# A change to a kernel

A Trainium2 kernel in Tile. Each change is traced through the code before it is run; then its result is given, and at the end why.

## The inputs

From the reference program:

~~~python
kernel_name = 'mk_xattn_ffn_d1_seqx_r4_2eec75'
~~~

The reference program's inputs, by name, type and shape:

~~~text
x: float32 [32, 128, 512]
ctx_2048: float32 [32, 128, 512]
L0_xattn_Wq: float32 [128, 128]
L0_xattn_bq: float32 [128]
L0_xattn_Wk: float32 [128, 128]
L0_xattn_bk: float32 [128]
L0_xattn_Wv: float32 [128, 128]
L0_xattn_bv: float32 [128]
L0_xattn_Wo: float32 [128, 128]
L0_xattn_bo: float32 [128]
L0_ffn_w_gate: float32 [2048, 512]
L0_ffn_w_up: float32 [2048, 512]
L0_ffn_w_down: float32 [512, 2048]
~~~

## The kernel

This version passes the check below.

~~~python
import heapq
from contextlib import ExitStack
import numpy as np
import concourse.bass as bass
import concourse.tile as tile
from concourse import mybir
from concourse._compat import with_exitstack
F32 = mybir.dt.float32
FR = mybir.dt.float32r
BF = mybir.dt.bfloat16
F8 = mybir.dt.float8e4
AF = mybir.ActivationFunctionType
ALU = mybir.AluOpType
AX = mybir.AxisListType
PSUM = bass.MemoryType.PSUM
DRAM = bass.MemoryType.DRAM
MAGIC = 12582912.0
EPS = 1e-5
def run_timeline(tc, phases):
    heap = []
    for k, (t0, t1, n, g, pr, nm, bs) in enumerate(phases):
        heapq.heappush(heap, (t0 + 0.5 * (t1 - t0) / n, k, 0))
    while heap:
        _, k, i = heapq.heappop(heap)
        t0, t1, n, g, pr, nm, bs = phases[k]
        LOG.append((tc.nc.next_id(), (nm, bs)))
        if pr:
            with tc.high_priority(offset=pr):
                r = next(g, heap)
        else:
            r = next(g, heap)
        if r is not heap:
            i += 1
            heapq.heappush(heap, (t0 + (i + 0.5) * (t1 - t0) / n, k, i))
LOG = []
CFG = {
    "load": (-2.6, -2.5, 0),
    "a": (-2.0, -1.3, 0),
    "st": (-1.25, -1.2, 0),
    "m": (-0.85, -0.35, 0),
    "e": (0.0, 0.5, 0),
    "o": (1.0, 1.6, 0),
    "gate": (1.65, 1.9, 0),
    "up": (1.9, 2.1, 0),
    "bfly": (2.05, 2.75, 0),
    "had": (2.75, 3.1, 0),
    "down": (3.15, 3.6, 0),
    "w": (-2.5, 0.0, 0),
}
@with_exitstack
def xattn_ffn(
    ctx: ExitStack,
    tc: tile.TileContext,
    x: bass.AP,
    cx: bass.AP,
    wq: bass.AP,
    wk: bass.AP,
    wvt: bass.AP,
    wv: bass.AP,
    wot: bass.AP,
    brp: bass.AP,
    bvo: bass.AP,
    wgt: bass.AP,
    wut: bass.AP,
    wdt: bass.AP,
    cosb: bass.AP,
    sinb: bass.AP,
    had: bass.AP,
    eye: bass.AP,
    out: bass.AP,
):
    nc = tc.nc
    NB, C, T = x.shape
    NI = wgt.shape[1] // 128
    const = ctx.enter_context(tc.tile_pool(name="const", bufs=1))
    wts = ctx.enter_context(tc.tile_pool(name="wts", bufs=1))
    xp = ctx.enter_context(tc.tile_pool(name="xp", bufs=2))
    rp = ctx.enter_context(tc.tile_pool(name="rp", bufs=1))
    sp = ctx.enter_context(tc.tile_pool(name="sp", bufs=4))
    pp = ctx.enter_context(tc.tile_pool(name="pp", bufs=7))
    op = ctx.enter_context(tc.tile_pool(name="op", bufs=1))
    sm = ctx.enter_context(tc.tile_pool(name="sm", bufs=2))
    fp = ctx.enter_context(tc.tile_pool(name="fp", bufs=1))
    ch = ctx.enter_context(tc.tile_pool(name="ch", bufs=2))
    x1p = ctx.enter_context(tc.tile_pool(name="x1p", bufs=4))
    dr = ctx.enter_context(tc.tile_pool(name="dr", bufs=3, space=DRAM))
    ps_s = ctx.enter_context(tc.tile_pool(name="ps_s", bufs=2, space=PSUM))
    ps_t = ctx.enter_context(tc.tile_pool(name="ps_t", bufs=2, space=PSUM))
    ps_a = ctx.enter_context(tc.tile_pool(name="ps_a", bufs=1, space=PSUM))
    ps_f = ctx.enter_context(tc.tile_pool(name="ps_f", bufs=2, space=PSUM))
    ps_m = ctx.enter_context(tc.tile_pool(name="ps_m", bufs=1, space=PSUM))
    def load(ap, shape, name, dt=F32):
        t = const.tile(shape, dt, name=name)
        nc.sync.dma_start(out=t, in_=ap)
        return t
    WQ = load(wq, [128, 128], "WQ")
    WK = load(wk, [128, 128], "WK")
    WVT = load(wvt, [128, 128], "WVT")
    BRP = load(brp, [128, 2], "BRP")
    COS = load(cosb, [128, T], "COS")
    SIN = load(sinb, [128, T], "SIN")
    EYE = load(eye, [128, 128], "EYE")
    MEPS = const.tile([128, 1], F32, name="MEPS")
    nc.vector.memset(MEPS, EPS)
    MHALF = const.tile([128, 1], F32, name="MHALF")
    nc.vector.memset(MHALF, -0.5)
    ones = const.tile([128, 128], F32, name="ones")
    nc.vector.memset(ones, 1.0)
    vas = []
    kss = []
    mts = []
    for i in range(3):
        va = const.tile([128, 4, 8, 32], F32, name=f"va{i}")
        nc.gpsimd.memset(va[:, :, :, 16:32], 1.0)
        vas.append(va)
    for i in range(2):
        mt = const.tile([128, 128], FR, name=f"mt{i}")
        nc.vector.memset(mt.bitcast(F32), 0.0)
        mts.append(mt)
    n1 = ch.tile([128, T], FR, name="hi")
    nc.vector.memset(n1[0:2].bitcast(F32), -1.0)
    for i in range(4):
        ks = sp.tile([128, 2, T], FR, name="ks")
        kss.append(ks)
        for e in range(2):
            for t in range(2):
                nc.sync.dma_start(out=ks[64 * e + 48 : 64 * e + 50, t, :].bitcast(F32), in_=n1[0:2].bitcast(F32))
    WOT = load(wot, [128, 128], "WOT")
    WVO = load(wv, [128, 128], "WVO")
    BVO = load(bvo, [128, 2], "BVO")
    HADF = load(had, [128, 128], "HADF")
    HAD = const.tile([128, 128], FR, name="HAD")
    nc.vector.tensor_copy(HAD, HADF)
    MAG = const.tile([128, 1], F32, name="MAG")
    nc.vector.memset(MAG, MAGIC)
    BO = const.tile([128, 1], F32, name="BO")
    pb = ps_m.tile([128, 512], F32, name="pm")
    nc.tensor.matmul(pb[:, 0:1], WOT, BVO[:, 0:1], start=True, stop=True)
    nc.vector.tensor_tensor(BO, pb[:, 0:1], BVO[:, 1:2], ALU.add)
    WGQ = wts.tile([128, 4, NI * 128], F8, name="WGQ")
    WUQ = wts.tile([128, 4, NI * 128], F8, name="WUQ")
    WDQ = wts.tile([128, NI, 512], F8, name="WDQ")
    SW = const.tile([128, 3], F32, name="SW")
    def ph_weights():
        acc = const.tile([128, 12], F32, name="acc")
        srcs = [
            (wgt.rearrange("(k p) i -> k p i", p=128), WGQ),
            (wut.rearrange("(k p) i -> k p i", p=128), WUQ),
            (wdt.rearrange("(k j p) i -> k p j i", p=128, j=4), WDQ.rearrange("p (k j) i -> p k (j i)", k=4)),
        ]
        n = 0
        for ps in range(2):
            for m, (src, dst) in enumerate(srcs):
                for k in range(4):
                    w = fp.tile([128, 2048], F32, name=("z0", "z1", "z0", "y")[n % 4], bufs=(2, 1, 2, 1)[n % 4])
                    n += 1
                    wv_ = w.rearrange("p (j i) -> p j i", j=4) if m == 2 else w
                    nc.sync.dma_start(out=wv_, in_=src[k])
                    if ps == 0:
                        nc.vector.tensor_reduce(
                            acc[:, 4 * m + k : 4 * m + k + 1], w, AX.X, ALU.add, apply_absolute_value=True
                        )
                    else:
                        nc.vector.tensor_scalar(w, w, SC[:, m : m + 1], MAGIC, ALU.mult, ALU.add)
                        nc.vector.tensor_scalar(w, w, -MAGIC, 1.0, ALU.add, ALU.min)
                        nc.vector.tensor_scalar(dst[:, k, :], w, -1.0, None, ALU.max, saturate=False)
                    yield
            if ps == 0:
                pw = ps_m.tile([128, 512], F32, name="pm")
                nc.tensor.matmul(pw[:, 0:12], ones, acc, start=True, stop=True)
                done.add(("w",))
                SC = const.tile([128, 3], F32, name="SC")
                nc.vector.tensor_reduce(
                    SW, pw[:, 0:12].rearrange("p (m c) -> p m c", c=4), AX.X, ALU.add
                )
                nc.vector.tensor_scalar(SW, SW, 1.0 / (NI * 128 * 512), EPS, ALU.mult, ALU.max)
                nc.vector.reciprocal(SC, SW)
                yield
    done = set()
    def need(*k):
        assert k in done, k
    st = [dict() for _ in range(NB)]
    def rstd_of(mv):
        r = sm.tile([128, 1], F32, name="rstd")
        nc.vector.tensor_tensor(r, mv[:, 1:2], MEPS, ALU.add)
        r2 = sm.tile([128, 1], F32, name="rstd2")
        nc.gpsimd.tensor_tensor(r2, r, MHALF, ALU.pow)
        return r2
    def stats(src):
        bs = sm.tile([128, 6], F32, name="bs")
        nc.vector.bn_stats(bs, src)
        mv = sm.tile([128, 2], F32, name="mv")
        nc.vector.bn_aggr(mv, bs)
        return mv
    def ph_load(b):
        s = st[b]
        s["x"] = xp.tile([128, T], F32, name="xt")
        nc.sync.dma_start(out=s["x"], in_=x[b])
        s["c"] = xp.tile([128, T], F32, name="ct")
        nc.sync.dma_start(out=s["c"], in_=cx[b])
    def proj(p, r, ct, ln):
        for dh in range(2):
            w = bass.ds(64 * r + 32 * dh, 32)
            nc.tensor.matmul(p[64 * dh + 32 : 64 * dh + 64, :], WK[:, w], ct, start=True, stop=True)
            nc.tensor.matmul(p[64 * dh : 64 * dh + 32, :], WQ[:, w], ln, start=True, stop=True)
    def ph_a(b):
        s = st[b]
        xt, ct = s["x"], s["c"]
        mv = stats(xt)
        r = rstd_of(mv)
        ln = xp.tile([128, T], F32, name="ln", bufs=1)
        nc.vector.tensor_scalar(ln, xt, mv[:, 0:1], r, ALU.subtract, ALU.mult)
        yield
        pr = ps_m.tile([128, 512], F32, name="pm")
        proj(pr, 0, ct, ln)
        R = rp.tile([128, T], F32, name="R")
        nc.scalar.activation(R, pr, AF.Identity, bias=BRP[:, 0:1])
        RR = rp.tile([128, T], F32, name="RR")
        nc.sync.dma_start(out=RR[0:64, :], in_=R[64:128, :])
        nc.sync.dma_start(out=RR[64:128, :], in_=R[0:64, :])
        yield
        X = rp.tile([128, 4, T], FR, name="X")
        pq = ps_m.tile([128, 512], F32, name="pm")
        proj(pq, 1, ct, ln)
        nc.scalar.activation(X[:, 1, :], pq, AF.Identity, bias=BRP[:, 1:2])
        nc.vector.scalar_tensor_tensor(
            X[:, 3, :], pq, BRP[:, 1:2], X[:, 1, :].bitcast(F32), ALU.add, ALU.subtract
        )
        yield
        pv = ps_m.tile([128, 512], F32, name="pm")
        for kt in range(4):
            nc.tensor.matmul(
                pv[:, bass.ts(kt, 128)], ct[:, bass.ts(kt, 128)], WVT, start=True, stop=True
            )
        if b >= 3:
            need("e", 2 * b - 5)
        nc.scalar.copy(
            vas[b % 3].rearrange("p k h d -> p (k h) d")[:, :, 0:16],
            pv.rearrange("p (kh d) -> p kh d", d=16),
        )
        yield
        nc.gpsimd.tensor_tensor(R, R, COS, ALU.mult)
        nc.gpsimd.tensor_tensor(RR, RR, SIN, ALU.mult)
        nc.gpsimd.tensor_tensor(R, R, RR, ALU.add)
        yield
        nc.scalar.copy(X[:, 0, :], R)
        nc.gpsimd.tensor_tensor(X[:, 2, :], R, X[:, 0, :].bitcast(F32), ALU.subtract)
        yield
        xd = dr.tile([8, 128, T], FR, name="xd")
        xf = X.bitcast(F32)
        xo = xd.bitcast(F32).rearrange("c p f -> p c f")
        nc.sync.dma_start(out=xo[:, 4:6], in_=xf[:, 0:2])
        nc.sync.dma_start(out=xo[:, 6:8], in_=xf[:, 0:2])
        nc.sync.dma_start(out=xo[:, 0:4], in_=xf)
        s["xd"] = xd
        done.add(("a", b))
    def ph_st(u):
        b, hf = divmod(u, 2)
        s = st[b]
        need("a", b)
        if u >= 4:
            need("e", u - 4)
        qs = sp.tile([128, 2, T], FR, name="qs")
        ks = kss[u % 4]
        s["qs", hf], s["ks", hf] = qs, ks
        v = s["xd"].bitcast(F32).rearrange("c (h s u d t e) f -> s e u (c h) d t f", h=2, s=2, d=4, u=2, e=2)
        for e in range(2):
            o = 64 * e
            nc.sync.dma_start(out=qs[o : o + 48].bitcast(F32), in_=v[0, e, hf, 0:12])
            nc.sync.dma_start(out=ks[o : o + 48].bitcast(F32), in_=v[1, e, hf, 4:16])
        yield
    def ph_m(u):
        b, hf = divmod(u, 2)
        s = st[b]
        qs, ks = s["qs", hf], s["ks", hf]
        M = sm.tile([128, 16], F32, name="M")
        for qt in range(4):
            for t in range(2):
                for e in range(2):
                    c = 4 * (2 * t + e) + qt
                    o = 64 * e
                    p = ps_s.tile([128, 512], F32, name="pS")
                    nc.tensor.matmul(
                        p, qs[o : o + 48, t, bass.ts(qt, 128)], ks[o : o + 48, t, :], start=True, stop=True
                    )
                    nc.vector.tensor_reduce(M[:, c : c + 1], p, AX.X, ALU.max)
                yield
        mt = mts[u % 2]
        nc.vector.tensor_copy(mt[:, 0:16], M)
        nc.vector.tensor_tensor(mt[:, 16:32], M, mt[:, 0:16].bitcast(F32), ALU.subtract)
        pm = ps_m.tile([128, 512], F32, name="pm")
        nc.tensor.transpose(pm[:, 0:128], mt.bitcast(F32), EYE)
        mT = sm.tile([32, 128], FR, name="mT")
        nc.scalar.copy(mT, pm[0:32, 0:128])
        md = dr.tile([2, 4, 512], FR, name="md")
        nc.sync.dma_start(out=md.bitcast(F32).rearrange("l h (q f) -> (l h q) f", f=128), in_=mT.bitcast(F32))
        mv = md.bitcast(F32).rearrange("l (t e) f -> e l t f", e=2)
        for e in range(2):
            nc.sync.dma_start(out=qs[64 * e + 48 : 64 * e + 50].bitcast(F32), in_=mv[e])
        done.add(("m", u))
        yield
    def ph_e(u):
        b, hf = divmod(u, 2)
        s = st[b]
        qs, ks = s["qs", hf], s["ks", hf]
        va = vas[b % 3]
        need("m", u)
        if hf == 0:
            s["ud"] = dr.tile([2, 128, T], F32, name="ud")
        ud = s["ud"]
        av = ps_a.tile([128, 512], F32, name="pav")
        for kt in range(4):
            Ps = []
            for i in range(4):
                t, o = i // 2, 64 * (i % 2)
                p = ps_t.tile([128, 512], F32, name="pT")
                nc.tensor.matmul(
                    p, ks[o : o + 50, t, bass.ts(kt, 128)], qs[o : o + 50, t, :], start=True, stop=True
                )
                P = pp.tile([128, T], F32, name="P")
                nc.scalar.activation(P, p, AF.Exp, scale=0.25)
                Ps.append(P)
                yield
            for i in range(4):
                w = va[:, kt, 4 * hf + i, :]
                nc.tensor.matmul(av[32 * i : 32 * i + 32, :], w, Ps[i], start=(kt == 0), stop=(kt == 3))
        U = op.tile([128, T], F32, name="U", bufs=2)
        nc.scalar.copy(U, av)
        nc.sync.dma_start(out=ud[hf], in_=U)
        done.add(("e", u))
        yield
    def ph_o(b):
        s = st[b]
        ud = s["ud"].rearrange("g (p r) f -> (g p) r f", r=32)
        need("e", 2 * b + 1)
        N = op.tile([128, T], F32, name="N")
        xr = op.tile([128, T], F32, name="xr")
        nc.sync.dma_start(out=xr, in_=x[b])
        nc.sync.dma_start(out=N, in_=ud[:, 0:16])
        sc = sm.tile([128, 32], F32, name="sc")
        nc.sync.dma_start(out=sc, in_=ud[:, 16, :].rearrange("h (c f) -> h c f", f=32))
        yield
        rc = sm.tile([128, 32], F32, name="rc")
        nc.vector.reciprocal(rc, sc)
        rd = dr.tile([8, T], F32, name="rd")
        nc.sync.dma_start(out=rd.rearrange("h (c f) -> (h c) f", f=32), in_=rc)
        RB = op.tile([128, T], F32, name="RB")
        nc.sync.dma_start(out=RB, in_=rd[:, None, :].to_broadcast([8, 16, T]))
        yield
        nc.gpsimd.tensor_tensor(N, N, RB, ALU.mult)
        po = ps_m.tile([128, 512], F32, name="pm")
        nc.tensor.matmul(po, WOT, N, start=True, stop=True)
        x1 = x1p.tile([128, T], F32, name="x1")
        nc.vector.scalar_tensor_tensor(x1, po, BO, xr, ALU.add, ALU.add)
        s["x1"] = x1
        yield
        mv = stats(x1)
        r = rstd_of(mv)
        l2 = xp.tile([128, T], F32, name="l2", bufs=1)
        nc.vector.tensor_scalar(l2, x1, mv[:, 0:1], r, ALU.subtract, ALU.mult)
        ax = sm.tile([128, 1], F32, name="ax")
        nc.vector.tensor_reduce(ax, l2, AX.X, ALU.max, apply_absolute_value=True)
        nc.vector.tensor_scalar(ax, ax, EPS, 1.0 / 128.0, ALU.max, ALU.mult)
        sx = sm.tile([128, 1], F32, name="sx")
        nc.vector.reciprocal(sx, ax)
        yield
        tk = sm.tile([128, 1], F32, name="tk", bufs=4)
        nc.vector.tensor_scalar(tk, ax, SW[:, 0:1], None, ALU.mult)
        cu = sm.tile([128, 1], F32, name="cu", bufs=4)
        s["tk"], s["cu"] = tk, cu
        nc.vector.tensor_scalar(cu, ax, SW[:, 1:2], (1.0 / np.sqrt(NI * 128)).item(), ALU.mult, ALU.mult)
        nc.vector.tensor_scalar(l2, l2, sx, MAGIC, ALU.mult, ALU.add)
        xq = xp.tile([128, T], BF, name="xq", bufs=1)
        nc.vector.tensor_scalar(xq, l2, -MAGIC, 127.0, ALU.add, ALU.min)
        yield
        xqT = fp.tile([128, 4, 128], BF, name="xqT", bufs=2)
        s["xqT"] = xqT
        nc.sync.dma_start_transpose(out=xqT, in_=xq)
        done.add(("o", b))
        yield
    def ffn_mm(p, xqT, W, c):
        for k in range(4):
            nc.tensor.matmul(p, xqT[:, k, :], W[:, k, bass.ts(c, 512)], start=(k == 0), stop=(k == 3))
    def ph_gate(b):
        s = st[b]
        need("o", b)
        need("w")
        xqT = s["xqT"]
        z = fp.tile([128, 2048], F32, name="z0", bufs=2)
        s["z"] = z
        ps = []
        for c in range(2):
            ps.append(ps_f.tile([128, 512], F32, name="pf"))
            ffn_mm(ps[c], xqT, WGQ, c)
            yield
        for c in range(4):
            if 0 < c < 3:
                ps.append(ps_f.tile([128, 512], F32, name="pf"))
                ffn_mm(ps[c + 1], xqT, WGQ, c + 1)
            nc.scalar.activation(z[:, bass.ts(c, 512)], ps[c], AF.Silu, scale=s["tk"])
        done.add(("gate", b))
        yield
    def ph_up(b):
        s = st[b]
        need("gate", b)
        xqT, z = s["xqT"], s["z"]
        for c in (0, 2, 1, 3):
            p = ps_f.tile([128, 512], F32, name="pf")
            ffn_mm(p, xqT, WUQ, c)
            zc = z[:, bass.ts(c, 512)]
            nc.vector.tensor_tensor(zc, zc, p, ALU.mult)
            done.add(("up", b, c))
            yield
    def ph_bfly(b):
        s = st[b]
        z0 = s["z"]
        z1 = fp.tile([128, 2048], F32, name="z1")
        src, dst = z0, z1
        for i, w in enumerate((1024, 512, 256, 128)):
            n = 1024 // w
            a = src.rearrange("p (n x w) -> p n x w", x=2, w=w)
            d = dst.rearrange("p (n x w) -> p n x w", x=2, w=w)
            for hf in range(2):
                if n == 1:
                    need("up", b, hf)
                    need("up", b, hf + 2)
                    u = (slice(None), 0, slice(None), slice(512 * hf, 512 * hf + 512))
                else:
                    u = (slice(None), slice(n // 2 * hf, n // 2 * hf + n // 2), slice(None), slice(None))
                av, dv = a[u], d[u]
                ix = lambda v, k: v[:, k] if n == 1 else v[:, :, k]
                nc.gpsimd.tensor_tensor(ix(dv, 0), ix(av, 0), ix(av, 1), ALU.add)
                yield
                nc.gpsimd.tensor_tensor(ix(dv, 1), ix(av, 0), ix(av, 1), ALU.subtract)
                if (i, hf) == (3, 1):
                    done.add(("bfly", b))
                yield
            src, dst = dst, src
    def ph_had(b):
        s = st[b]
        z = s["z"]
        need("bfly", b)
        y = fp.tile([128, 2048], F32, name="y")
        s["y"] = y
        ya = sm.tile([128, 2], F32, name="ya")
        for c in range(4):
            p = ps_f.tile([128, 4, 128], F32, name="pf")
            for i in range(4):
                nc.tensor.transpose(p[:, i, :], z[:, bass.ts(4 * c + i, 128)], EYE)
            hi = ch.tile([128, 4, 128], FR, name="hi")
            nc.scalar.copy(hi, p)
            lo = ch.tile([128, 4, 128], FR, name="lo")
            nc.vector.tensor_tensor(lo, p, hi.bitcast(F32), ALU.subtract)
            yield
            p = ps_f.tile([128, 4, 128], F32, name="pf")
            for i in range(4):
                nc.tensor.matmul(p[:, i, :], hi[:, i, :], HAD, start=True, stop=False)
                nc.tensor.matmul(p[:, i, :], lo[:, i, :], HAD, start=False, stop=True)
            nc.scalar.copy(y[:, bass.ts(c, 512)], p.rearrange("p i f -> p (i f)"))
            if c % 2 == 1:
                nc.vector.tensor_reduce(
                    ya[:, c // 2 : c // 2 + 1], y[:, bass.ts(c // 2, 1024)], AX.X, ALU.max, apply_absolute_value=True
                )
            yield
        yc = sm.tile([128, 1], F32, name="yc")
        yr = sm.tile([128, 1], F32, name="yr")
        nc.vector.tensor_tensor(yc, ya[:, 0:1], ya[:, 1:2], ALU.max)
        nc.vector.tensor_scalar(yc, yc, s["cu"], EPS, ALU.mult, ALU.max)
        nc.vector.tensor_scalar(yc, yc, 1.0 / 128.0, None, ALU.mult)
        nc.vector.reciprocal(yr, yc)
        nc.vector.tensor_scalar(yc, yc, SW[:, 2:3], None, ALU.mult)
        nc.vector.tensor_scalar(yr, yr, s["cu"], None, ALU.mult)
        s["yc"], s["yr"] = yc, yr
        done.add(("had", b))
        yield
    def ph_down(b):
        s = st[b]
        need("had", b)
        y, yc, yr = s["y"], s["yc"], s["yr"]
        yq = fp.tile([128, 2048], BF, name="yq")
        for hf in range(2):
            w = bass.ts(hf, 1024)
            nc.scalar.activation(y[:, w], y[:, w], AF.Identity, scale=yr, bias=MAG)
            nc.vector.tensor_scalar(yq[:, w], y[:, w], -MAGIC, 127.0, ALU.add, ALU.min)
            yield
        yT = fp.tile([128, NI, 128], BF, name="yT")
        nc.sync.dma_start_transpose(out=yT, in_=yq)
        yield
        yield
        p = ps_f.tile([128, 512], F32, name="pf")
        for j in range(NI):
            nc.tensor.matmul(p, yT[:, j, :], WDQ[:, j, :], start=(j == 0), stop=(j == NI - 1))
            if j % 8 == 7:
                yield
        ot = op.tile([128, T], F32, name="ot")
        nc.vector.scalar_tensor_tensor(ot, p, yc, s["x1"], ALU.mult, ALU.add)
        nc.sync.dma_start(out=out[b], in_=ot)
        yield
    def gen_load(b):
        ph_load(b)
        yield
    ph = []
    def add(name, base, n, g):
        t0, t1, pr = CFG[name]
        ph.append((base + t0, base + t1, n, g, pr, name, base))
    for b in range(NB):
        add("load", b, 1, gen_load(b))
        add("a", b, 6, ph_a(b))
        for hf in range(2):
            u = 2 * b + hf
            h = b + 0.5 * hf
            add("st", h, 1, ph_st(u))
            add("m", h, 5, ph_m(u))
            add("e", h, 17, ph_e(u))
        add("o", b, 7, ph_o(b))
        add("gate", b, 3, ph_gate(b))
        add("up", b, 4, ph_up(b))
        add("bfly", b, 16, ph_bfly(b))
        add("had", b, 9, ph_had(b))
        add("down", b, 7, ph_down(b))
    add("w", 0, 25, ph_weights())
    run_timeline(tc, ph)
_INS = ["x", "cx", "wq", "wk", "wvt", "wv", "wot", "brp", "bvo", "wgt", "wut", "wdt",
        "cosb", "sinb", "had", "eye"]
def _layout(i):
    f = np.float32
    a = {k: np.asarray(v) for k, v in i.items()}
    T = a["x"].shape[2]
    def rows(w, d0):
        w = w.reshape(2, 4, 16, -1)[:, :, d0 : d0 + 8].reshape(2, 4, 2, 4, -1)
        return w.transpose(2, 0, 3, 1, 4).reshape(64, -1)
    r = {"x": a["x"], "cx": a["ctx_2048"]}
    for n in "qk":
        w = a["L0_xattn_W" + n]
        r["w" + n] = np.concatenate([rows(w, 0), rows(w, 8)]).T
    bq, bk = a["L0_xattn_bq"], a["L0_xattn_bk"]
    b = [np.stack([rows(z, d).reshape(2, 32) for z in (bq, bk)], 1).reshape(128) for d in (0, 8)]
    r["brp"] = np.stack(b, 1)
    r["wvt"] = a["L0_xattn_Wv"].T
    r["wv"] = a["L0_xattn_Wv"]
    r["wot"] = a["L0_xattn_Wo"].T
    r["bvo"] = np.stack([a["L0_xattn_bv"], a["L0_xattn_bo"]], 1)
    r["wgt"] = a["L0_ffn_w_gate"].T
    r["wut"] = a["L0_ffn_w_up"].T
    r["wdt"] = a["L0_ffn_w_down"].T
    theta = (f(1.0) / f(10000.0) ** (np.arange(0, 8, 2, dtype=f) / f(8))).astype(f)
    ang = np.arange(T, dtype=f)[None, :] * theta[:, None]
    co, si = np.cos(ang).astype(f), np.sin(ang).astype(f)
    c8 = np.tile(np.repeat(co, 4, 0), (2, 1))
    s8 = np.tile(np.repeat(si, 4, 0), (2, 1))
    r["cosb"] = np.tile(c8, (4, 1))
    r["sinb"] = np.concatenate([-s8, -s8, s8, s8], 0)
    h = np.ones((1, 1), f)
    while h.shape[0] < 128:
        h = np.block([[h, h], [h, -h]])
    r["had"] = h
    r["eye"] = np.eye(128, dtype=f)
    return {k: np.ascontiguousarray(r[k], dtype=f) for k in _INS}
def kernel(**inputs):
    import concourse.bacc as _bacc
    import concourse.tile as _tile
    from concourse.bass_utils import run_bass_kernel_spmd as _run
    arrays = _layout(inputs)
    nc = _bacc.Bacc("TRN2", target_bir_lowering=False, num_devices=1)
    args = [nc.dram_tensor(k, v.shape, F32, kind="ExternalInput").ap() for k, v in arrays.items()]
    args.append(nc.dram_tensor("out", arrays["x"].shape, F32, kind="ExternalOutput").ap())
    with _tile.TileContext(nc) as tc:
        xattn_ffn(tc, *args)
    r = _run(nc, [arrays], core_ids=[0])
    return r.results[0]["out"]
~~~

## The check

Each version is built for the chip and then run in the instruction-level simulator with its race detector on. The run must end, and the outputs must be finite and agree with the reference within bounds. A version can fail by a data race, a semaphore race, a deadlock, NaN or inf, wrong values, a read of memory that it has not written, or a refusal by the build. The simulator fills memory that was never written with NaN and refuses most reads of bytes that still belong to an earlier tile. Tile gives a tile its slot at its first write; tiles of one tag take their slots in the order in which the code first writes them, while other ready work may be reordered; a deadlock over slots is found when the kernel is built. The race detector takes semaphore waits and drains, with what follows from them, as order. Queue order serves between TensorE's matmuls and transposes, except in the row-tile case below; on another engine it does not order a compute instruction's write after an earlier compute instruction's read, whatever the distance. It also counts as data races, when nothing orders them, two engines on one PSUM bank and 32-partition quadrant, reads included; two matmuls from different row tiles of one tiling mode into one bank and quadrant; and two Pool instructions in which different Q7 cores both read or both write the same 16 partitions, the cores being counted from each operand's start partition. A wait on an engine's compute instruction covers its earlier compute instructions. Most reads of SBUF or PSUM bytes last written under another tensor's name are refused, padding included.

## Change 1, to the kernel above

~~~diff
--- before.py
+++ after.py
@@ -519,7 +519,8 @@
         add("had", b, 9, ph_had(b))
         add("down", b, 7, ph_down(b))
     add("w", 0, 25, ph_weights())
-    run_timeline(tc, ph)
+    with tc.manual_schedule():
+        run_timeline(tc, ph)
 _INS = ["x", "cx", "wq", "wk", "wvt", "wv", "wot", "brp", "bvo", "wgt", "wut", "wdt",
         "cosb", "sinb", "had", "eye"]
 def _layout(i):
~~~

### Trace

1. The diff has one hunk. `run_timeline(tc, ph)` moves inside `with tc.manual_schedule():`. No tile, tag, shape, index, bank or semaphore line changes. What it touches is the order in which instructions of every phase reach the engines, and so the order in which tags such as `pf`, `pm`, `P`, `z0`, `hi` take and give back slots. Setup before the call stays outside.

2. Meaning of the context. The body of `manual_schedule` is not printed. Its name suggests that the written order becomes the engine order, with no reordering of ready work. The remaining question is whether the written order, taken literally, lets every slot be freed before its next tenant needs it. Data dependencies alone always point backwards in written order; only slot releases can point forwards.

3. Written order. `run_timeline` pops step i of a phase at base + t0 + (i+0.5)(t1-t0)/n. It is enough that the last unfinished use of a tile comes before the first write of the tile `bufs` later in its tag.

4. `pm`, one slot. In `ph_a` the `pr`, `pq`, `pv` tiles are each written and read before the next `yield`; so are the transpose in `ph_m`, `po` in `ph_o` and `pw` in `ph_weights`. No holder crosses a yield, so this closes.

5. `pS` and `pT`, two slots each: each tile is reduced or exponentiated in the step that writes it. `P`, seven slots: four live per `kt`, consumed at the next resume. `ph_e` for h ends at h+0.485 and the next starts at h+0.515, so `pav` does not overlap itself either. Closes.

6. SBUF tags.
   - `xt`/`ct`: loaded at b-2.55, last read near b-1.59, reused at b-0.55.
   - `qs`: written at h-1.225, last read h+0.485, reused h+0.775.
   - `z0`: gate b at 1.86, `ph_had` ends 3.1, reuse at 3.86; the weight loads on the same tag end by 0.
   - `z1`: 2.05 to 2.73, reuse after 3.05.
   - `y`: 2.77 to about 3.25, reuse 3.77.
   - `x1`: 1.21 to 3.57, reuse 5.21.
   - `xqT`: 1.47 to 2.1, reuse 3.47.

   All have their last use first in written order.

7. `pf`, two slots, shared by `ph_gate`, `ph_up`, `ph_had`, `ph_down`. `ph_gate` is different: `ps.append(ps_f.tile(...))` with `ffn_mm(ps[c], xqT, WGQ, c)` runs in steps 0 and 1, and the only readers, `nc.scalar.activation(z[...], ps[c], AF.Silu, ...)`, come in step 2. For gate(1) these steps are at 2.692, 2.775 and 2.858.

8. Who else writes `pf` in that window? had(0) spans 2.75 to 3.1 in 9 steps: 2.769, 2.808, 2.847, 2.886. Step 0 at 2.769 takes the second slot, transposes, and both readers (`nc.scalar.copy(hi, p)` and the `lo` subtraction) follow at once, so it is freed. Gate(1) step 1 at 2.775 takes it for `ps[1]`. Both slots now hold unread gate results.

9. had(0) step 1 at 2.808 then writes a new `p` with `nc.tensor.matmul(p[:, i, :], hi[:, i, :], HAD, ...)`. It needs the slot of gate's `ps[0]`, freed by the Silu of gate step 2, written at 2.858. In the same had step `nc.scalar.copy(y[...], p...)` is written ahead of that Silu on ScalarE. The Trainium skill's PSUM page states that ScalarE's queue is strict FIFO.

10. In literal order: TensorE's had matmul waits for the Silu; the Silu stands behind the copy on ScalarE; the copy waits for the had matmul. That is a cycle. Before the change, the Silu was ready work that could be moved ahead of the copy, which breaks it. The collision recurs for each pair gate(b), had(b-1), and needs only two batches; the test `if b >= 3` suggests more than that.

11. `ph_down` holds one `pf` from 3.44 to 3.57; the next gate is at 3.69 and had at 3.75, so no second collision. `ph_up` reads at once. Sync among phases is otherwise unaltered, so races are not newly suggested.

12. Weighing: the `pf` cycle is certain if written order is kept, and would be found at build. The residual doubt is the unprinted behaviour of `manual_schedule`. The forecast is a deadlock over the `pf` slots.

Verdict before the run: it deadlocks (chance of passing: 8 in 100).

### Result

The version deadlocked.

~~~text
DeadlockException: Deadlock detected!
Tile pf_1921 (needed by I-1922, InstMatmult from kernel.py::457) is waiting for a slot of tag 'pf' (without tag= or offset=, a tile's tag is its name) of pool 'ps_f' (bufs=2); all of that tag's slots are held by pf_1835, pf_1890.
If the tiles on a line above must be live at the same time, raise bufs= for their tag or give some of them another tag.
  line 568, in kernel: with _tile.TileContext(nc) as tc:
~~~

## Trying a fix

Steps 7 to 10 found this fault. `pf_1921`, wanted by matmul I-1922 on line 457 (had's `hi` product), finds both `ps_f` slots held by `pf_1835` and `pf_1890`, gate's `ps[0]` and `ps[1]`. Each gate tile must be read in the step that writes it.

~~~diff
--- before.py
+++ after.py
@@ -389,14 +389,10 @@
         z = fp.tile([128, 2048], F32, name="z0", bufs=2)
         s["z"] = z
-        ps = []
-        for c in range(2):
-            ps.append(ps_f.tile([128, 512], F32, name="pf"))
-            ffn_mm(ps[c], xqT, WGQ, c)
-            yield
         for c in range(4):
-            if 0 < c < 3:
-                ps.append(ps_f.tile([128, 512], F32, name="pf"))
-                ffn_mm(ps[c + 1], xqT, WGQ, c + 1)
-            nc.scalar.activation(z[:, bass.ts(c, 512)], ps[c], AF.Silu, scale=s["tk"])
+            if c > 0:
+                yield
+            p = ps_f.tile([128, 512], F32, name="pf")
+            ffn_mm(p, xqT, WGQ, c)
+            nc.scalar.activation(z[:, bass.ts(c, 512)], p, AF.Silu, scale=s["tk"])
         done.add(("gate", b))
         yield
@@ -514,5 +510,5 @@
             add("e", h, 17, ph_e(u))
         add("o", b, 7, ph_o(b))
-        add("gate", b, 3, ph_gate(b))
+        add("gate", b, 4, ph_gate(b))
         add("up", b, 4, ph_up(b))
         add("bfly", b, 16, ph_bfly(b))
~~~

Gate, up and had now leave no unread `pf` tile at a yield. Only `ph_down` holds one, from 3.44 to 3.57, when no other phase writes the tag. Gate's fourth step at 1.869 marks it done before up starts at 1.925. Space is unchanged, and the other tags close in written order. The remaining risk is an unprinted rule of `manual_schedule` or a later fault that the build stop hid. Chance of passing: 85 in 100.

The patched version passed the check.

The pass shows that no other slot fault or race that the check finds remained. The patch cures the fault; it was not run on a chip. It gives up gate's lead of one matmul group over the Silu in written order. Steps of had already fell between gate's steps, and now they also fall between its Silu instructions. "Each gate tile must be read in the step that writes it" is too strong: a slot free when had asks suffices. `ph_down` still holds a tile across yields, safe by its times.

## Why change 1 failed

The deciding rule is that a slot is freed only after the last use of its tile, so under a pinned order that use must not be written, on its engine, behind an instruction that depends on the one that waits for the slot. It comes from the message and the code. Without `manual_schedule` the scheduler could move gate's Silu ahead of had's matmul, which protected the same lines in the first kernel.

On a chip. The build stops while the instructions are being ordered, so no program exists and nothing reaches a chip.

The trace in hindsight. The forecast was right, and by the real cause. Steps 7 to 10 decided it, and what they say of the pair gate(1) and had(0) holds.

Step 6 has some inexact times. The last read of `qs` is in the sixteenth step of `ph_e`, at h+0.456; the step at h+0.485 reads `P`, `va`, `av` and `U`, but not `qs`. The first write of `z1` is at 2.072, not 2.05, and the last read of `xqT` is at 2.075, not 2.1. The first write of `y` is in had step 1, at 2.808, so its reuse is at 3.808; 2.77 is where `tile()` is called. The conclusions stand.

Step 2 rested on a guess about the unprinted `manual_schedule`; the result settles that doubt, since the written order did bind. Step 9 leaned on ScalarE's FIFO queue, though the stop came earlier, over a slot during ordering. Step 10's recurrence for later pairs was not shown, as the build stopped at the first. The trace named no second fault, and the patched version showed none.

To carry over. When a change pins Tile's instruction order to the written order, look in each interleaved generator for tiles written before a `yield` and last used after it, and count whether these and the tiles of the steps falling between ever need more slots of one tag than it has.
